# A change to a kernel

A Trainium2 kernel in raw Bass for eight cores. Each change is traced through the code before it is run; then its result is given, and at the end why.

## The inputs

From the reference program:

~~~python
kernel_name = 'mk_seq_postln_d1_jaxref_r8_8a362b'
~~~

The reference program's inputs, by name, type and shape, before any split over the cores:

~~~text
L0_attn_x: float32 [16, 512, 128]
L0_attn_Wq: float32 [128, 128]
L0_attn_bq: float32 [128]
L0_attn_Wk: float32 [128, 128]
L0_attn_bk: float32 [128]
L0_attn_Wv: float32 [128, 128]
L0_attn_bv: float32 [128]
L0_attn_Wo: float32 [128, 128]
L0_attn_bo: float32 [128]
L0_attn_Wks: float32 [128]
L0_attn_bks: float32 []
L0_ffn_gate_w: float32 [8, 128]
L0_ffn_w1: float32 [8, 128, 128]
L0_ffn_w2: float32 [8, 128, 128]
L0_ffn_w3: float32 [8, 128, 128]
L0_ffn_w1s: float32 [1, 128, 128]
L0_ffn_w2s: float32 [1, 128, 128]
L0_ffn_w3s: float32 [1, 128, 128]
~~~

## The kernel

This version passes the check below. Parts that the changes do not touch are left out, as marked.

~~~python
from contextlib import ExitStack
import numpy as np
import concourse.bass as bass
from concourse import mybir
ALU = mybir.AluOpType
ACT = mybir.ActivationFunctionType
F32 = mybir.dt.float32
BF16 = mybir.dt.bfloat16
F32R = mybir.dt.float32r
AX_X = mybir.AxisListType.X
CORES = 8
P = 128
BATCH, T, C = 16, 512, 128
SEQS = BATCH // CORES
HEADS = 16
HS = C // HEADS
KEEP = 64
QB = 64
NBLK = T // QB
NCAND = NBLK - 1
TURNS = SEQS * NBLK
EXPERTS = 8
NE = EXPERTS + 1
HIDDEN = 128
TILES = T // P
UNITS = 2
UT = SEQS * TILES // UNITS
UTOK = UT * P
SCALE = 1.0 / HS ** 0.5
EPS = 1e-5
MASKED = -1e30
KVS = 2 * C + 1
HALVES = 2
SLOTS = HEADS // HALVES
PAIRS = SLOTS // 2
GRP = 4
VW = C + HS
VRING = 3
KRING = 3
SHARED = EXPERTS
ORDER = [SHARED] + list(range(EXPERTS))
N_UP = UNITS * NE
BIG = -MASKED
CONST_PARTS = [("ident", P), ("before", P), ("seen", P), ("future", P), ("future0", P), ("minus_same", P),
               ("slot", KEEP), ("times", QB), ("lower8", EXPERTS * EXPERTS), ("head", SLOTS)]
def shape_constants():
    r = np.arange(P)[:, None]
    c = np.arange(P)[None, :]
    u = r % QB
# ... lines 50 to 62 left out
def post_ln_layer(nc, x, x_t, wq_t, bq, w_kvs, b_kvs, wo_t, bo, gate_t, w1, w3, w2, consts, out):
    gate_dram = nc.dram_tensor("gate_dram", (UNITS, EXPERTS, UTOK), F32, kind="Internal").ap()
    with ExitStack() as ctx:
        def sb(name, shape, dt=F32):
            return ctx.enter_context(nc.sbuf_tensor(name, shape, dt))
        def bank(name):
            return ctx.enter_context(nc.psum_tensor(name, [P, 512], F32))
        def sem(name):
            return ctx.enter_context(nc.semaphore(name))
        table = sb("table", [P, sum(w for _, w in CONST_PARTS)])
        at, tables = 0, {}
# ... lines 74 to 81 left out
        minus_same_bf = sb("minus_same_bf", [P, P], BF16)
# ... lines 83 to 105 left out
        qbd_hl = sb("qbd_hl", [P, SEQS, NBLK, 2, SLOTS, QB], F32R)
        qbd_bf = sb("qbd_bf", [P, SEQS, NBLK, SLOTS, QB], BF16)
        kvs = sb("kvs", [P, SEQS, 2, KVS])
        vals = sb("vals", [P, SEQS, VRING, GRP * VW])
        kt_hi = sb("kt_hi", [P, SEQS, KRING, P], F32R)
        kt_lo = sb("kt_lo", [P, SEQS, KRING, P], F32R)
        kt_bf = sb("kt_bf", [P, SEQS, KRING, P], BF16)
# ... lines 113 to 120 left out
        probs = sb("probs", [P, 2, HEADS, QB])
# ... lines 122 to 133 left out
        x1t = xt_sb
        lmax = sb("lmax", [P, UT])
        lsub = sb("lsub", [P, UT, EXPERTS])
        lexp = sb("lexp", [P, UT, EXPERTS])
        lsum = sb("lsum", [P, UT])
        linv = sb("linv", [P, UT])
        score = sb("score", [P, UT, EXPERTS])
        better = sb("better", [P, UT, EXPERTS, EXPERTS])
        equal = sb("equal", [P, UT, EXPERTS, EXPERTS])
        rank8 = sb("rank8", [P, UT, EXPERTS])
        gate = sb("gate", [P, UT, EXPERTS])
        gate_rows = sb("gate_rows", [EXPERTS, UTOK])
        gate_b = [sb("gate_b", [P, EXPERTS, UTOK]),
                  qbd_bf[:].rearrange("p s k j q -> p (s k j q)").bitcast(F32).rearrange("p (e t) -> p e t", e=EXPERTS)]
        n_in = 2 * NE * HIDDEN
        arrivals = gate_b[0][:].rearrange("p e t -> p (e t)")
        w_in = arrivals[:, 0:n_in].rearrange("p (w e h) -> p w e h", w=2, e=NE)
        xe = kvs[:].rearrange("p s k v -> p (s k v)")[:, 0:2 * UTOK].rearrange("p (b t) -> p b t", b=2)
        halves_of_x = q_hl[:].rearrange("p s k v q -> p s (k v q)").rearrange("p s (w t) -> p s w t", w=2)
        x_hi, x_lo = halves_of_x[:, :, 0, :], halves_of_x[:, :, 1, :]
        silu_g = probs[:, 0].rearrange("p h q -> p (h q)").rearrange("p (b t) -> p b t", t=UTOK)
        hid = probs[:, 1].rearrange("p h q -> p (h q)").rearrange("p (b t) -> p b t", t=UTOK)
        z2 = z1
        y_sb = xn_sb[:].rearrange("p s t c -> p (s t) c").rearrange("p (u j) c -> p u j c", j=UT)
        bank_a = [bank("bank_a0"), bank("bank_a1")]
        bank_b = [bank("bank_b0"), bank("bank_b1")]
        bank_kv = [bank("bank_kv0"), bank("bank_kv1")]
        bank_o = bank("bank_o")
        bank_m = bank("bank_m")
        wq_in, wkvs_in, bias_in, bo_in = sem("wq_in"), sem("wkvs_in"), sem("bias_in"), sem("bo_in")
        spread_bf_in, spread_hl_in = [sem("spread_bf_in0"), sem("spread_bf_in1")], [sem("spread_hl_in0"), sem("spread_hl_in1")]
        table_in, weights_in = sem("table_in"), sem("weights_in")
        xt_in = [sem(f"xt_in{s}") for s in range(SEQS)]
        xn_in = sem("xn_in")
        gate_out = sem("gate_out")
        gate_in = [[sem(f"gate_in{u}_{e}") for e in range(EXPERTS)] for u in range(UNITS)]
        y_out = sem("y_out")
        q_done, kv_done, tp_done, count_done = sem("q_done"), sem("kv_done"), sem("tp_done"), sem("count_done")
        a_done, b_done, o_done, y_done = sem("a_done"), sem("b_done"), sem("o_done"), sem("y_done")
        x1t_done, logit_done, gatet_done = sem("x1t_done"), sem("logit_done"), sem("gatet_done")
        g_done, u_done, ffn_done = sem("g_done"), sem("u_done"), sem("ffn_done")
        q_ready, kt_ready, exp_done = sem("q_ready"), sem("kt_ready"), sem("exp_done")
        qlo_ready, maxmask_ready = sem("qlo_ready"), sem("maxmask_ready")
        bq_row_ready, bq_done, bq_ready = sem("bq_row_ready"), sem("bq_done"), sem("bq_ready")
        bq_in, qbd_zeroed, wq_ready, wkvs_ready = sem("bq_in"), sem("qbd_zeroed"), sem("wq_ready"), sem("wkvs_ready")
        bias_ready, bias_new_zeroed, bias_new_ready = sem("bias_ready"), sem("bias_new_zeroed"), sem("bias_new_ready")
        x1t_ready, lexp_ready, gate_rows_ready = sem("x1t_ready"), sem("lexp_ready"), sem("gate_rows_ready")
        silu_done, x_hi_ready, w_hi_ready = sem("silu_done"), sem("x_hi_ready"), sem("w_hi_ready")
        wo_in = sem("wo_in")
        tables_ready, ones_zeroed = sem("tables_ready"), sem("ones_zeroed")
        qbf_ready, qhi_ready, q_lo_done = sem("qbf_ready"), sem("qhi_ready"), sem("q_lo_done")
        kvs_ready, ties_done, beats_ready = sem("kvs_ready"), sem("ties_done"), sem("beats_ready")
        perm_ready, mask_ready, max_ready = sem("perm_ready"), sem("mask_ready"), sem("max_ready")
        rden_done, attn_ready, z1_ready = sem("rden_done"), sem("attn_ready"), sem("z1_ready")
        stats_done, mv_ready, x1_ready, shift_ready = sem("stats_done"), sem("mv_ready"), sem("x1_ready"), sem("shift_ready")
        gate_step, lsub_ready, gate_ready = sem("gate_step"), sem("lsub_ready"), sem("gate_ready")
        hid_ready, x_lo_ready = sem("hid_ready"), [sem("x_lo_ready0"), sem("x_lo_ready1")]
        z2_ready, stats2_done, mv2_ready, y_ready = sem("z2_ready"), sem("stats2_done"), sem("mv2_ready"), sem("y_ready")
        half_set, vals_zeroed = sem("half_set"), sem("vals_zeroed")
        kt_lo_ready, kt_hi_ready, vals_ready = sem("kt_lo_ready"), sem("kt_hi_ready"), sem("vals_ready")
        weighted, res_ready, w_lo_ready = sem("weighted"), sem("res_ready"), sem("w_lo_ready")
        var_done, rstd_ready = sem("var_done"), sem("rstd_ready")
        var2_done, rstd2_ready, xe_ready = sem("var2_done"), sem("rstd2_ready"), sem("xe_ready")
        N_WEIGHTS = 4
        HALF_ROWS = [slice(P // HALVES * g, P // HALVES * (g + 1)) for g in range(HALVES)]
        FIRST = 2
        SPREAD = 16 * SLOTS
        ZEROING = 3
        W_PIECE = NE // 3
        W_PIECES = [(w, slice(e, e + W_PIECE)) for w in range(2) for e in range(0, NE, W_PIECE)]
        W_HI_AT, W_LO_AT = 7, 8
        BY_POOL = (6,)
        def wait(eng, s, count):
            if count > 0:
                eng.wait_ge(s, count)
        def turn_of(i):
            return i % SEQS, i // SEQS
        def cand_of(k):
            return max(k, 1)
        def nth(s, c):
            return SEQS * (c - 1) + s + 1
        def by_head_dim(ap):
            return ap.rearrange("p (g s d) -> p g d s", g=HALVES, s=SLOTS)
        def in_rows(ap):
            return ap.rearrange("p (g d s) -> p g d s", g=HALVES, s=SLOTS)
        def slot_rows(h):
            return slice(h, P, SLOTS)
        def nth_tile(s, t):
            return SEQS * t + s + 1
        def place(s, t):
            half = TILES // UNITS
            return t // half, half * s + t % half
        def y_bank(s, t):
            return bank_o if (s, t) == (SEQS - 1, TILES - 1) else bank_m
        def mask_of(s, k):
            return mask0[:] if k == 0 else mask[:, s, k - 1, :]
        def banks_of(n):
            return bank_a if n % 2 == 0 else bank_b
        def x_of(n):
            return x1t[:, n // NE, :] if n % NE == 0 else xe[:, n % 2, :]
        block = ctx.enter_context(nc.Block())
        @block.sync
        def _(sp):
            sp.dma_start(xt_sb[:, 0, :], x_t[0]).then_inc(xt_in[0], 16)
            sp.dma_start(wkvs_in_sb[:], w_kvs).then_inc(wkvs_in, 16)
            sp.dma_start(table[:], consts).then_inc(table_in, 16)
            sp.dma_start(xt_sb[:, 1, :], x_t[1]).then_inc(xt_in[1], 16)
            for s in range(SEQS):
                sp.dma_start(xn_sb[:, s], x[s].rearrange("(t p) c -> p t c", p=P)).then_inc(xn_in, 16)
            sp.wait_ge(qbd_zeroed, ZEROING)
            for s in range(SEQS):
                sp.wait_ge(q_ready, s + 1)
                for h in range(SLOTS):
                    sp.dma_start(qbd_bf[slot_rows(h), s, FIRST:NBLK, h, :],
                                 q_bf[slot_rows(h), s, FIRST * QB:T].rearrange("p (k q) -> p k q", q=QB)
                                 ).then_inc(spread_bf_in[s], 16)
                sp.wait_ge(q_lo_done, s + 1)
                for h in range(SLOTS):
                    sp.dma_start(qbd_hl[slot_rows(h), s, FIRST:NBLK, :, h, :].rearrange("p k v q -> p (k v) q").bitcast(F32),
                                 q_hl[slot_rows(h), s, FIRST:NBLK].rearrange("p k v q -> p (k v) q").bitcast(F32)
                                 ).then_inc(spread_hl_in[s], 16)
            sp.dma_start(wo_sb[:], wo_t).then_inc(wo_in, 16)
            for dst, src in [(gate_w[:], gate_t), (w_in[:, 0], w1), (w_in[:, 1], w3), (w2_sb[:], w2)]:
                sp.dma_start(dst, src).then_inc(weights_in, 16)
            for u in range(UNITS):
                sp.wait_ge(gate_rows_ready, u + 1)
                sp.dma_start(gate_dram[u], gate_rows[:]).then_inc(gate_out, 16)
                sp.wait_ge(gate_out, 16 * u + 16)
                if u == 0:
                    sp.wait_ge(w_lo_ready, len(W_PIECES))
                else:
                    sp.wait_ge(a_done, HALVES * TURNS)
                for e in range(EXPERTS):
                    sp.dma_start(gate_b[u][:, e, :], gate_dram[u, e].partition_broadcast(P)).then_inc(gate_in[u][e], 16)
            half = TILES // UNITS
            for u in range(UNITS):
                sp.wait_ge(y_ready, u + 1)
                for s in range(SEQS):
                    sp.dma_start(out[s].rearrange("(t p) c -> p t c", p=P)[:, half * u:half * (u + 1), :],
                                 y_sb[:, u, half * s:half * (s + 1), :]).then_inc(y_out, 16)
            sp.wait_ge(y_out, 16 * UNITS * SEQS)
        @block.gpsimd
        def _(pool):
            pool.memset(minus_half[:], -0.5).then_inc(half_set, 1)
            pool.memset(eps[:], EPS).then_inc(half_set, 1)
            pool.memset(too_many[:], -(KEEP - 0.5) * BIG).then_inc(half_set, 1)
            pool.memset(vals[:], 0.0).then_inc(vals_zeroed, 1)
            pool.memset(qbd_hl[:, 0, FIRST:NBLK].bitcast(F32), 0.0).then_inc(qbd_zeroed, 1)
            pool.memset(qbd_hl[:, 1, FIRST:NBLK - 3].bitcast(F32), 0.0).then_inc(qbd_zeroed, 1)
            pool.wait_ge(half_set, 3)
            pool.wait_ge(vals_zeroed, 1)
            def spread_lo(s):
                shape = [P, FIRST, SLOTS, QB]
                pool.tensor_tensor(
                    qbd_hl[:, s, 0:FIRST, 1], q_hl[:, s, 0:FIRST, 1].unsqueeze(2).to_broadcast(shape),
                    tables["head"].unsqueeze(1).unsqueeze(3).to_broadcast(shape), ALU.mult).then_inc(qlo_ready, 1)
            def chosen(s, c):
                pool.wait_ge(beats_ready, nth(s, c))
                wait(pool, kv_done, nth(s, c) - 1 if c > 1 else s)
                pool.tensor_scalar(perm[:], tables["slot"], wins[:], None, ALU.is_equal).then_inc(perm_ready, 1)
            def max_less_mask(i):
                s, k = turn_of(i)
                if k > 0:
                    pool.wait_ge(mask_ready, nth(s, k))
                for g in range(HALVES):
                    pool.wait_ge(max_ready, HALVES * i + g + 1)
                    wait(pool, b_done, HALVES * (i - 2) + g + 1 if i > 1 else 0)
                    pool.tensor_tensor(maxmask[:, i % 2, g], rowmax[:, i % 2, g].unsqueeze(2).to_broadcast([P, PAIRS, P]),
                                       mask_of(s, k).unsqueeze(1).to_broadcast([P, PAIRS, P]), ALU.add).then_inc(maxmask_ready, 1)
            def spread_values(s, c):
                pool.wait_ge(kvs_ready, nth(s, c))
                wait(pool, o_done, SEQS * (c - VRING) + s + 1 if c > VRING else 0)
                pool.tensor_copy(
                    vals[:, s, c % VRING].rearrange("p (j w) -> p j w", w=VW)[:, :, 0:C].rearrange(
                        "p j (g m) -> p j g m", g=GRP)[:, :, :, 0:HS],
                    kvs[:, s, c % 2, C:2 * C].rearrange("p (g j i) -> p j g i", g=GRP, j=GRP)).then_inc(vals_ready, 1)
            def weigh(i):
                pool.wait_ge(exp_done, HALVES * i + 2)
                e = probs[0:QB, i % 2]
                pool.tensor_tensor(e, e, tables["times"][0:QB, :].unsqueeze(1).to_broadcast([QB, HEADS, QB]),
                                   ALU.mult).then_inc(weighted, 1)
            def inverse_deviation(u, sets, moments_ready, per_unit, added, ready):
                pool.wait_ge(moments_ready, per_unit * (u + 1))
                if sets == 0:
                    wait(pool, x1_ready, u)
                pool.tensor_tensor(var[:, sets], mv[:, sets, :, 1], eps[:], ALU.add).then_inc(added, 1)
                pool.wait_ge(added, u + 1)
                pool.tensor_tensor(rstd[:, sets], var[:, sets], minus_half[:], ALU.pow).then_inc(ready, 1)
            def scale_x(n):
                u, e = n // NE, n % NE
                if e == 0:
                    return
                pool.wait_ge(gate_in[u][ORDER[e]], 16)
                if n == 1:
                    pool.wait_ge(beats_ready, nth(SEQS - 1, NCAND))
                    pool.wait_ge(tp_done, nth(SEQS - 1, NCAND))
                wait(pool, x_lo_ready[n % 2], n // 2)
                pool.tensor_tensor(x_of(n), x1t[:, u, :], gate_b[u][:, ORDER[e], :], ALU.mult).then_inc(xe_ready, 1)
            def lower_x(n):
                pool.wait_ge(x_hi_ready, n + 1)
                pool.tensor_tensor(x_lo[:, n % 2, :], x_of(n), x_hi[:, n % 2, :], ALU.subtract).then_inc(x_lo_ready[n % 2], 1)
            pool.wait_ge(table_in, 16)
            def begin(s):
                pool.wait_ge(q_lo_done, s + 1)
                spread_lo(s)
                spread_values(s, 1)
            begin(0)
            for i in range(TURNS + 2):
# ... lines 342 to 373 left out
        def _(pe):
            def mm(out_, lhs, rhs, start=True, stop=True):
                return pe.matmul(out_, lhs, rhs, start=start, stop=stop, skip_group_check=True)
            m_read = [q_lo_done, 0]
            def use_bank_m(reader, count_after):
                wait(pe, *m_read)
                m_read[:] = reader, count_after
            def turn_bq():
                pe.wait_ge(bq_row_ready, 2)
                mm(bank_o[:, 0:1], bq_row[:], ones_row[:]).then_inc(bq_done, 1)
            def queries(s):
                pe.wait_ge(xt_in[s], 16)
                use_bank_m(q_lo_done, s + 1)
                mm(bank_m[:], wq_sb[:], xt_sb[:, s, :]).then_inc(q_done, 1)
            def project(s, c):
                if c == 1:
                    pe.wait_ge(xt_in[s], 16)
                    mm(bank_kv[s][:, 0:KVS], xt_sb[:, s, 0:P], wkvs_sb[:]).then_inc(kv_done, 1)
                    return
                pe.wait_ge(mask_ready, nth(s, c - 1))
                mm(bank_kv[s][KEEP:P, 0:KVS], xt_sb[:, s, QB * c:QB * (c + 1)], wkvs_sb[:])
                pe.wait_ge(perm_ready, nth(s, c - 1))
                mm(bank_kv[s][0:KEEP, 0:KVS], perm[:], kvs[:, s, (c - 1) % 2, :]).then_inc(kv_done, 1)
            def turn(s, c):
                pe.wait_ge(kvs_ready, nth(s, c))
                pe.transpose(bank_kv[s][:, 3 * P:4 * P], kvs[:, s, c % 2, 2 * C:KVS].to_broadcast([P, P]), ident)
                use_bank_m(kt_lo_ready, nth(s, c))
                pe.transpose(bank_m[:, 0:P], kvs[:, s, c % 2, 0:C], ident).then_inc(tp_done, 1)
            def count(s, c):
                pe.wait_ge(beats_ready, nth(s, c))
                mm(bank_kv[s][:, 3 * P:4 * P], seen_bf[:], beats[:], stop=False)
                mm(bank_kv[s][:, 3 * P:4 * P], ident_bf[:], future_bf[:], start=False).then_inc(count_done, 1)
            def logits_a(i):
                s, k = turn_of(i)
                c = cand_of(k)
                if k < FIRST:
                    pe.wait_ge(qbf_ready, s + 1)
                else:
                    pe.wait_ge(spread_bf_in[s], SPREAD)
                pe.wait_ge(kt_ready, nth(s, c))
                if k > 0:
                    pe.wait_ge(mask_ready, nth(s, k))
                for g in range(HALVES):
                    wait(pe, max_ready, HALVES * (i - 1) + g + 1 if i else 0)
                    rows = HALF_ROWS[g]
                    mm(bank_a[g][:], minus_same_bf[rows, :], mask_of(s, k)[rows, :].unsqueeze(1).to_broadcast([P // HALVES, PAIRS, P]),
                       stop=False)
                for p in range(PAIRS):
                    for g in range(HALVES):
                        rows = HALF_ROWS[g]
                        last = mm(bank_a[g][:, p * P:(p + 1) * P],
                                  qbd_bf[rows, s, k, 2 * p:2 * p + 2, :].rearrange("p h q -> p (h q)"),
                                  kt_bf[rows, s, c % KRING, :], start=False, stop=p == PAIRS - 1)
                        if p == PAIRS - 1:
                            last.then_inc(a_done, 1)
            def logits_b(i):
                s, k = turn_of(i)
                c = cand_of(k)
                if k < FIRST:
                    pe.wait_ge(qhi_ready, s + 1)
                    pe.wait_ge(qlo_ready, s + 1)
                else:
                    pe.wait_ge(spread_hl_in[s], SPREAD)
                pe.wait_ge(kt_lo_ready, nth(s, c))
                for n, (k_, v) in enumerate(((kt_hi, 0), (kt_hi, 1), (kt_lo, 0))):
                    for g in range(HALVES):
                        if n == 0:
                            wait(pe, exp_done, HALVES * (i - 1) + g + 1 if i else 0)
                        rows = HALF_ROWS[g]
                        mm(bank_b[g][:], k_[rows, s, c % KRING, :], qbd_hl[rows, s, k, v].rearrange("p h q -> p (h q)"),
                           start=n == 0, stop=False)
                for g in range(HALVES):
                    pe.wait_ge(maxmask_ready, HALVES * i + g + 1)
                    for p in range(PAIRS):
                        last = mm(bank_b[g][:, p * P:(p + 1) * P],
                                  maxmask[:, i % 2, g, p], negid_bf[:],
                                  start=False, stop=p == PAIRS - 1)
                    last.then_inc(b_done, 1)
            def values(i):
                s, k = turn_of(i)
                c = cand_of(k)
                wait(pe, attn_ready, i)
                pe.wait_ge(vals_ready, nth(s, c))
                pe.wait_ge(exp_done, HALVES * i + 2)
                if k == 0:
                    pe.wait_ge(weighted, s + 1)
                for col in range(2):
                    for j in range(GRP):
                        for g in range(GRP):
                            rows = slice(32 * g, 32 * g + 32)
                            lhs = ones_head[:, j, :] if col else vals[:, s, c % VRING, C * j + 32 * g:C * j + 32 * g + 32]
                            last = mm(bank_o[rows, QB * col:QB * (col + 1)], lhs, probs[:, i % 2, GRP * g + j, :],
                                      start=col == 0 and j == 0, stop=j == GRP - 1)
                last.then_inc(o_done, 1)
            def project_out(s, t):
                n = nth_tile(s, t)
                pe.wait_ge(attn_ready, SEQS * (2 * t + 1) + s + 1)
                if n == 1:
                    pe.wait_ge(wo_in, 16)
                if n < SEQS * TILES:
                    use_bank_m(z1_ready, n)
                mm(y_bank(s, t)[:, 0:C], attn[:, s].rearrange("p k q -> p (k q)"), wo_sb[:]).then_inc(y_done, 1)
            def turn_x1(u):
                pe.wait_ge(x1_ready, u + 1)
                use_bank_m(x1t_ready, u + 1)
                for t in range(UT):
                    last = pe.transpose(bank_m[:, t * P:(t + 1) * P], x1[:, u, t, :], ident)
                last.then_inc(x1t_done, 1)
            def gate_logits(u):
                use_bank_m(lsub_ready, u + 1)
                for t in range(UT):
                    last = mm(bank_m[:, EXPERTS * t:EXPERTS * (t + 1)], x1t[:, u, t * P:(t + 1) * P], gate_w[:])
                last.then_inc(logit_done, 1)
            def turn_gates(u):
                pe.wait_ge(gate_ready, u + 1)
                use_bank_m(gate_rows_ready, u + 1)
                for t in range(UT):
                    last = pe.transpose(bank_m[0:EXPERTS, t * P:(t + 1) * P], gate[:, t, :], ident)
                last.then_inc(gatet_done, 1)
            def up(n):
                e = ORDER[n % NE]
                if n == 0:
                    pe.wait_ge(max_ready, HALVES * TURNS)
                    pe.wait_ge(w_lo_ready, len(W_PIECES))
                elif n == 1:
                    pe.wait_ge(exp_done, HALVES * TURNS)
                else:
                    pe.wait_ge(hid_ready, n - 1)
                pe.wait_ge(x_lo_ready[n % 2], n // 2 + 1)
                hi, lo = x_hi[:, n % 2, :], x_lo[:, n % 2, :]
                for w, (bank_, done) in enumerate(zip(banks_of(n), (g_done, u_done))):
                    mm(bank_[:], w_hi[:, w, e, :], hi, stop=False)
                    mm(bank_[:], w_hi[:, w, e, :], lo, start=False, stop=False)
                    mm(bank_[:], w_lo[:, w, e, :], hi, start=False).then_inc(done, 1)
            def down(n):
                u, e = n // NE, n % NE
                pe.wait_ge(hid_ready, n + 1)
                if e == 0:
                    pe.wait_ge(mask_ready, nth(SEQS - 1, NCAND))
                    pe.wait_ge(kt_lo_ready, nth(SEQS - 1, NCAND))
                for t in range(UT):
                    last = mm(bank_kv[u][:, t * C:(t + 1) * C], hid[:, n % 2, t * P:(t + 1) * P], w2_sb[:, ORDER[e], :],
                              start=e == 0 and t == 0, stop=e == NE - 1)
                if e == NE - 1:
                    last.then_inc(ffn_done, 1)
            turn_bq()
            pe.wait_ge(wq_ready, 1)
            queries(0)
            pe.wait_ge(wkvs_ready, 2)
            for s in range(SEQS):
                project(s, 1)
            pe.wait_ge(table_in, 16)
            turn(0, 1)
            pe.wait_ge(tables_ready, 1)
            for i in range(TURNS + 2):
                s, k = turn_of(i)
                s1, k1 = turn_of(i - 1)
                if 1 <= i and k1 + 2 <= NCAND:
                    turn(s1, k1 + 2)
                if i < TURNS:
                    logits_a(i)
                if i == 0:
                    queries(1)
                if i < TURNS and k < NCAND:
                    count(s, k + 1)
                if i == 13:
                    gate_logits(0)
                if 1 <= i <= TURNS:
                    logits_b(i - 1)
                if i >= 4 and turn_of(i - 4)[1] % 2 == 1:
                    project_out(turn_of(i - 4)[0], turn_of(i - 4)[1] // 2)
                if i == 14:
                    turn_gates(0)
                if i == 0:
                    turn(1, 1)
                if i < TURNS and k + 2 <= NCAND:
                    project(s, k + 2)
                if i == TURNS:
                    up(0)
                if i >= 2:
                    values(i - 2)
# ... lines 555 to 570 left out
        def _(act):
            act.dma_start(bq_in_row[:], bq.rearrange("c o -> o c")).then_inc(bq_in, 16)
            act.dma_start(wq_in_sb[:], wq_t).then_inc(wq_in, 16)
            act.dma_start(bias_k_in[:], b_kvs[:, 0:C].to_broadcast([P, C])).then_inc(bias_in, 16)
            act.dma_start(bias_all[:, C:KVS], b_kvs[:, C:KVS].to_broadcast([P, KVS - C])).then_inc(bias_in, 16)
            act.dma_start(bo_sb[:], bo.to_broadcast([P, C])).then_inc(bo_in, 16)
            act.wait_ge(half_set, 3)
            act.activation(warm[:], eps[:], ACT.Exp)
# ... lines 579 to 584 left out
            def queries(s):
                act.wait_ge(q_done, s + 1)
                act.activation(q_bf[:, s], bank_m[:], ACT.Identity, bias=bq_sb[:])
                act.activation(q_hl[:, s, :, 0, :], bank_m[:].rearrange("p (k q) -> p k q", q=QB), ACT.Identity,
                               bias=bq_sb[:]).then_inc(q_ready, 1)
            def keys(s, c):
                act.wait_ge(tp_done, nth(s, c))
                if c > KRING:
                    act.wait_ge(b_done, HALVES * (SEQS * (c - KRING) + s + 1))
                act.activation(kt_hi[:, s, c % KRING, :], bank_m[:, 0:P], ACT.Copy).then_inc(kt_hi_ready, 1)
                act.activation(kt_bf[:, s, c % KRING, :], bank_m[:, 0:P], ACT.Copy).then_inc(kt_ready, 1)
            def masks(s, c):
                act.wait_ge(count_done, nth(s, c))
                act.activation(mask[:, s, c - 1, :], bank_kv[s][:, 3 * P:4 * P], ACT.Relu, bias=too_many[:],
                               scale=BIG).then_inc(mask_ready, 1)
            def exps(i, g):
                act.wait_ge(b_done, HALVES * i + g + 1)
                act.activation(probs[:, i % 2, SLOTS * g:SLOTS * (g + 1)].rearrange("p h q -> p (h q)"),
                               bank_b[g][:], ACT.Exp, scale=SCALE).then_inc(exp_done, 1)
            def norm1(u):
                act.wait_ge(shift_ready, u + 1)
                act.wait_ge(rstd_ready, u + 1)
                for t in range(UT):
                    last = act.activation(x1[:, u, t, :], z1[:, u, t, :], ACT.Identity, bias=shift[:, t:t + 1],
                                          scale=rstd[:, 0, t:t + 1])
                last.then_inc(x1_ready, 1)
            def copy_x1t(u):
                act.wait_ge(x1t_done, u + 1)
                act.wait_ge(kv_done, nth(SEQS - 1, NCAND))
                act.activation(x1t[:, u], bank_m[:], ACT.Copy).then_inc(x1t_ready, 1)
            def exp_gates(u):
                act.wait_ge(lsub_ready, u + 1)
                act.activation(lexp[:], lsub[:], ACT.Exp).then_inc(lexp_ready, 1)
            def copy_gates(u):
                act.wait_ge(gatet_done, u + 1)
                wait(act, gate_out, 16 * u)
                act.activation(gate_rows[:], bank_m[0:EXPERTS, :], ACT.Copy).then_inc(gate_rows_ready, 1)
            def upper_x(n):
                if n < 2:
                    act.wait_ge(qhi_ready, SEQS)
                    act.wait_ge(qlo_ready, SEQS)
                    act.wait_ge(spread_hl_in[n], SPREAD)
                    act.wait_ge(b_done, HALVES * SEQS * FIRST)
                wait(act, u_done, n - 1)
                if n % NE:
                    act.wait_ge(xe_ready, n - n // NE)
                else:
                    act.wait_ge(x1t_ready, n // NE + 1)
                act.activation(x_hi[:, n % 2, :], x_of(n), ACT.Copy).then_inc(x_hi_ready, 1)
            def silu(n):
                act.wait_ge(g_done, n + 1)
                if n < 2:
                    act.wait_ge(o_done, TURNS - 1)
                wait(act, hid_ready, n - 1)
                act.activation(silu_g[:, n % 2], banks_of(n)[0][:], ACT.Silu).then_inc(silu_done, 1)
            queries(0)
# ... lines 641 to 680 left out
        def _(dve):
# ... lines 682 to 686 left out
            dve.tensor_copy(in_rows(bq_row[:]), by_head_dim(bq_in_row[:])).then_inc(bq_row_ready, 1)
            dve.memset(qbd_hl[:, 1, NBLK - 3:NBLK].bitcast(F32), 0.0).then_inc(qbd_zeroed, 1)
            dve.wait_ge(bq_done, 1)
            dve.tensor_copy(bq_sb[:], bank_o[:, 0:1]).then_inc(bq_ready, 1)
# ... lines 691 to 698 left out
            dve.tensor_copy(minus_same_bf[:], tables["minus_same"])
            dve.tensor_scalar(mask0[:], tables["future0"], BIG, None, ALU.mult).then_inc(tables_ready, 1)
            def spread(from_, to, done):
                shape = [P, FIRST, SLOTS, QB]
                dve.tensor_tensor(to, from_.unsqueeze(2).to_broadcast(shape),
                                  tables["head"].unsqueeze(1).unsqueeze(3).to_broadcast(shape), ALU.mult).then_inc(done, 1)
            def spread_bf(s):
                spread(q_bf[:, s, 0:FIRST * QB].rearrange("p (k q) -> p k q", q=QB), qbd_bf[:, s, 0:FIRST], qbf_ready)
            def spread_hi(s):
                spread(q_hl[:, s, 0:FIRST, 0], qbd_hl[:, s, 0:FIRST, 0], qhi_ready)
            def split_q(s):
                dve.wait_ge(q_ready, s + 1)
                dve.scalar_tensor_tensor(q_hl[:, s, :, 1, :], bank_m[:].rearrange("p (k q) -> p k q", q=QB), bq_sb[:],
                                         q_hl[:, s, :, 0, :], ALU.add, ALU.subtract).then_inc(q_lo_done, 1)
            def split_keys(s, c):
                dve.wait_ge(kt_hi_ready, nth(s, c))
                dve.wait_ge(kt_ready, nth(s, c))
                dve.tensor_tensor(kt_lo[:, s, c % KRING, :], bank_m[:, 0:P], kt_hi[:, s, c % KRING, :],
                                  ALU.subtract).then_inc(kt_lo_ready, 1)
            def candidates(s, c):
                dve.wait_ge(kv_done, nth(s, c))
                if c > 2:
                    dve.wait_ge(vals_ready, nth(s, c - 2))
                bias = bias_all if c == 1 else bias_new
                if c == 2 and s == 0:
                    dve.wait_ge(bias_new_ready, 1)
                dve.tensor_tensor(kvs[:, s, c % 2, :], bank_kv[s][:, 0:KVS], bias[:], ALU.add).then_inc(kvs_ready, 1)
            def ranks(s, c):
                dve.wait_ge(tp_done, nth(s, c))
                own = kvs[:, s, c % 2, 2 * C:KVS]
                others = bank_kv[s][:, 3 * P:4 * P]
                dve.scalar_tensor_tensor(ties[:], others, own, tables["before"], ALU.is_equal, ALU.mult).then_inc(ties_done, 1)
                dve.wait_ge(ties_done, nth(s, c))
                wait(dve, count_done, nth(s, c) - 1)
                wait(dve, perm_ready, min(nth(s, c) - 1, SEQS * (NCAND - 1)))
                dve.scalar_tensor_tensor(beats[:], others, own, ties[:], ALU.is_lt, ALU.add,
                                         accum_out=wins[:]).then_inc(beats_ready, 1)
            def maxima(i):
                wait(dve, maxmask_ready, HALVES * (i - 1))
                for g in range(HALVES):
                    dve.wait_ge(a_done, HALVES * i + g + 1)
                    dve.tensor_reduce(rowmax[:, i % 2, g], bank_a[g][:].rearrange("p (a j) -> p a j", a=PAIRS),
                                      AX_X, ALU.max).then_inc(max_ready, 1)
            def normalise(i):
                s, k = turn_of(i)
                dve.wait_ge(o_done, i + 1)
                dve.reciprocal(rden[:], bank_o[:, QB:2 * QB]).then_inc(rden_done, 1)
                dve.wait_ge(rden_done, i + 1)
                if k >= 2 and k % 2 == 0:
                    dve.wait_ge(y_done, nth_tile(s, k // 2 - 1))
                dve.tensor_tensor(attn[:, s, k % 2, :], bank_o[:, 0:QB], rden[:], ALU.mult).then_inc(attn_ready, 1)
            def residual(s, t):
                u, j = place(s, t)
                n = nth_tile(s, t)
                dve.wait_ge(y_done, n)
                if t == 0:
                    dve.wait_ge(res_ready, s + 1)
                dve.tensor_tensor(z1[:, u, j, :], y_bank(s, t)[:, 0:C], xn_sb[:, s, t, :], ALU.add).then_inc(z1_ready, 1)
            def tile_moments(s, t):
                u, j = place(s, t)
                n = nth_tile(s, t)
                dve.wait_ge(z1_ready, n)
                if s == 0 and t == TILES // UNITS:
                    dve.wait_ge(shift_ready, 1)
                dve.bn_stats(stats[:, 0, j, :], z1[:, u, j, :]).then_inc(stats_done, 1)
                dve.wait_ge(stats_done, n)
                dve.bn_aggr(mv[:, 0, j, :], stats[:, 0, j, :]).then_inc(mv_ready, 1)
            def shift1(u):
                dve.wait_ge(rstd_ready, u + 1)
                wait(dve, x1_ready, u)
                dve.scalar_tensor_tensor(shift[:], mv[:, 0, :, 0], -1.0, rstd[:, 0], ALU.mult, ALU.mult).then_inc(shift_ready, 1)
            def norm2_moments(u):
                dve.wait_ge(ffn_done, u + 1)
                dve.tensor_tensor(z2[:, u], bank_kv[u][:].rearrange("p (t c) -> p t c", c=C), x1[:, u], ALU.add).then_inc(z2_ready, 1)
                dve.wait_ge(z2_ready, u + 1)
                for t in range(UT):
                    dve.bn_stats(stats[:, 1, t, :], z2[:, u, t, :]).then_inc(stats2_done, 1)
                dve.wait_ge(stats2_done, UT * (u + 1))
                for t in range(UT):
                    last = dve.bn_aggr(mv[:, 1, t, :], stats[:, 1, t, :])
                last.then_inc(mv2_ready, 1)
            def norm2(u):
                dve.wait_ge(rstd2_ready, u + 1)
                for t in range(UT):
                    last = dve.tensor_scalar(y_sb[:, u, t, :], z2[:, u, t, :], mv[:, 1, t, 0:1], rstd[:, 1, t:t + 1],
                                             ALU.subtract, ALU.mult)
                last.then_inc(y_ready, 1)
            over_e = [P, UT, EXPERTS]
            over_ee = [P, UT, EXPERTS, EXPERTS]
            GATE_STEPS = 9
            def gates_shift(u):
                logits = bank_m[:, 0:UT * EXPERTS].rearrange("p (t e) -> p t e", e=EXPERTS)
                dve.wait_ge(logit_done, u + 1)
                dve.tensor_reduce(lmax[:], logits, AX_X, ALU.max).then_inc(gate_step, 1)
                dve.wait_ge(gate_step, GATE_STEPS * u + 1)
                dve.tensor_tensor(lsub[:], logits, lmax[:].unsqueeze(2).to_broadcast(over_e),
                                  ALU.subtract).then_inc(lsub_ready, 1)
            def gate_chain(u, ins, at_):
                ins.then_inc(gate_step, 1)
                dve.wait_ge(gate_step, GATE_STEPS * u + at_)
            def pairs_of_scores():
                return score[:].unsqueeze(2).to_broadcast(over_ee), score[:].unsqueeze(3).to_broadcast(over_ee)
            def gates_softmax(u):
                dve.wait_ge(lexp_ready, u + 1)
                gate_chain(u, dve.tensor_reduce(lsum[:], lexp[:], AX_X, ALU.add), 2)
                gate_chain(u, dve.reciprocal(linv[:], lsum[:]), 3)
                gate_chain(u, dve.tensor_tensor(score[:], lexp[:], linv[:].unsqueeze(2).to_broadcast(over_e), ALU.mult), 4)
                other, own = pairs_of_scores()
                gate_chain(u, dve.tensor_tensor(equal[:], other, own, ALU.is_equal), 5)
                ee = equal[:].rearrange("p t e f -> p t (e f)")
                gate_chain(u, dve.tensor_tensor(ee, ee, tables["lower8"].unsqueeze(1).to_broadcast(
                    [P, UT, EXPERTS ** 2]), ALU.mult), 6)
            def gates_choose(u):
                other, own = pairs_of_scores()
                gate_chain(u, dve.tensor_tensor(better[:], other, own, ALU.is_gt), 7)
                gate_chain(u, dve.tensor_tensor(better[:], better[:], equal[:], ALU.add), 8)
                gate_chain(u, dve.tensor_reduce(rank8[:], better[:], AX_X, ALU.add), 9)
                dve.scalar_tensor_tensor(gate[:], rank8[:], 1.5, score[:], ALU.is_lt, ALU.mult).then_inc(gate_ready, 1)
            def lower_x(n):
                dve.wait_ge(x_hi_ready, n + 1)
                dve.tensor_tensor(x_lo[:, n % 2, :], x_of(n), x_hi[:, n % 2, :], ALU.subtract).then_inc(x_lo_ready[n % 2], 1)
            def hidden(n):
                dve.wait_ge(silu_done, n + 1)
                dve.wait_ge(u_done, n + 1)
                dve.tensor_tensor(hid[:, n % 2, :], silu_g[:, n % 2], banks_of(n)[1][:], ALU.mult).then_inc(hid_ready, 1)
# ... lines 824 to 888 left out
def kernel(**inputs):
# ... lines 890 to 909 left out
    for core in range(CORES):
# ... lines 911 to 913 left out
    args = [nc.dram_tensor(n, v.shape, mybir.dt.from_np(v.dtype), kind="ExternalInput").ap() for n, v in maps[0].items()]
    args.append(nc.dram_tensor("out_y", (SEQS, T, C), F32, kind="ExternalOutput").ap())
# ... lines 916 to 919 left out
~~~

## The check

Each version is built for the chip and then run in the instruction-level simulator with its race detector on. The run must end, and the outputs must be finite and agree with the reference within bounds. A version can fail by a data race, a semaphore race, a deadlock, NaN or inf, wrong values, a read of memory that it has not written, or a refusal by the build. The simulator fills memory that was never written with NaN and refuses most reads of bytes that still belong to an earlier tile. The race detector takes semaphore waits and drains, with what follows from them, as order. Queue order serves between TensorE's matmuls and transposes, except in the row-tile case below; on another engine it does not order a compute instruction's write after an earlier compute instruction's read, whatever the distance. It also counts as data races, when nothing orders them, two engines on one PSUM bank and 32-partition quadrant, reads included; two matmuls from different row tiles of one tiling mode into one bank and quadrant; and two Pool instructions in which different Q7 cores both read or both write the same 16 partitions, the cores being counted from each operand's start partition. A wait on an engine's compute instruction covers its earlier compute instructions. Most reads of SBUF or PSUM bytes last written under another tensor's name are refused, padding included.

## Change 1, to the kernel above

~~~diff
--- before.py
+++ after.py
@@ -31,9 +31,10 @@
 MASKED = -1e30
 KVS = 2 * C + 1
 HALVES = 2
-SLOTS = HEADS // HALVES
-PAIRS = SLOTS // 2
 GRP = 4
+SLOTS = HEADS // GRP
+PER_BANK = HEADS // HALVES
+PAIRS = PER_BANK // 2
 VW = C + HS
 VRING = 3
 KRING = 3
@@ -143,12 +144,11 @@
         rank8 = sb("rank8", [P, UT, EXPERTS])
         gate = sb("gate", [P, UT, EXPERTS])
         gate_rows = sb("gate_rows", [EXPERTS, UTOK])
-        gate_b = [sb("gate_b", [P, EXPERTS, UTOK]),
-                  qbd_bf[:].rearrange("p s k j q -> p (s k j q)").bitcast(F32).rearrange("p (e t) -> p e t", e=EXPERTS)]
+        gate_b = [sb("gate_b0", [P, EXPERTS, UTOK]), sb("gate_b1", [P, EXPERTS, UTOK])]
         n_in = 2 * NE * HIDDEN
         arrivals = gate_b[0][:].rearrange("p e t -> p (e t)")
         w_in = arrivals[:, 0:n_in].rearrange("p (w e h) -> p w e h", w=2, e=NE)
-        xe = kvs[:].rearrange("p s k v -> p (s k v)")[:, 0:2 * UTOK].rearrange("p (b t) -> p b t", b=2)
+        xe = sb("xe", [P, 2, UTOK])
         halves_of_x = q_hl[:].rearrange("p s k v q -> p s (k v q)").rearrange("p s (w t) -> p s w t", w=2)
         x_hi, x_lo = halves_of_x[:, :, 0, :], halves_of_x[:, :, 1, :]
         silu_g = probs[:, 0].rearrange("p h q -> p (h q)").rearrange("p (b t) -> p b t", t=UTOK)
@@ -170,6 +170,7 @@
         y_out = sem("y_out")
         q_done, kv_done, tp_done, count_done = sem("q_done"), sem("kv_done"), sem("tp_done"), sem("count_done")
         a_done, b_done, o_done, y_done = sem("a_done"), sem("b_done"), sem("o_done"), sem("y_done")
+        tiles_done = sem("tiles_done")
         x1t_done, logit_done, gatet_done = sem("x1t_done"), sem("logit_done"), sem("gatet_done")
         g_done, u_done, ffn_done = sem("g_done"), sem("u_done"), sem("ffn_done")
         q_ready, kt_ready, exp_done = sem("q_ready"), sem("kt_ready"), sem("exp_done")
@@ -195,7 +196,8 @@
         var_done, rstd_ready = sem("var_done"), sem("rstd_ready")
         var2_done, rstd2_ready, xe_ready = sem("var2_done"), sem("rstd2_ready"), sem("xe_ready")
         N_WEIGHTS = 4
-        HALF_ROWS = [slice(P // HALVES * g, P // HALVES * (g + 1)) for g in range(HALVES)]
+        GROUP = P // GRP
+        GROUP_ROWS = [slice(GROUP * g, GROUP * (g + 1)) for g in range(GRP)]
         FIRST = 2
         SPREAD = 16 * SLOTS
         ZEROING = 3
@@ -213,9 +215,9 @@
         def nth(s, c):
             return SEQS * (c - 1) + s + 1
         def by_head_dim(ap):
-            return ap.rearrange("p (g s d) -> p g d s", g=HALVES, s=SLOTS)
+            return ap.rearrange("p (g s d) -> p g d s", g=GRP, s=SLOTS)
         def in_rows(ap):
-            return ap.rearrange("p (g d s) -> p g d s", g=HALVES, s=SLOTS)
+            return ap.rearrange("p (g d s) -> p g d s", g=GRP, s=SLOTS)
         def slot_rows(h):
             return slice(h, P, SLOTS)
         def nth_tile(s, t):
@@ -261,8 +263,6 @@
                 sp.wait_ge(gate_out, 16 * u + 16)
                 if u == 0:
                     sp.wait_ge(w_lo_ready, len(W_PIECES))
-                else:
-                    sp.wait_ge(a_done, HALVES * TURNS)
                 for e in range(EXPERTS):
                     sp.dma_start(gate_b[u][:, e, :], gate_dram[u, e].partition_broadcast(P)).then_inc(gate_in[u][e], 16)
             half = TILES // UNITS
@@ -324,9 +324,6 @@
                 if e == 0:
                     return
                 pool.wait_ge(gate_in[u][ORDER[e]], 16)
-                if n == 1:
-                    pool.wait_ge(beats_ready, nth(SEQS - 1, NCAND))
-                    pool.wait_ge(tp_done, nth(SEQS - 1, NCAND))
                 wait(pool, x_lo_ready[n % 2], n // 2)
                 pool.tensor_tensor(x_of(n), x1t[:, u, :], gate_b[u][:, ORDER[e], :], ALU.mult).then_inc(xe_ready, 1)
             def lower_x(n):
@@ -403,45 +400,63 @@
                 pe.wait_ge(beats_ready, nth(s, c))
                 mm(bank_kv[s][:, 3 * P:4 * P], seen_bf[:], beats[:], stop=False)
                 mm(bank_kv[s][:, 3 * P:4 * P], ident_bf[:], future_bf[:], start=False).then_inc(count_done, 1)
-            def logits_a(i):
+            def ready_for_a(i):
                 s, k = turn_of(i)
-                c = cand_of(k)
                 if k < FIRST:
                     pe.wait_ge(qbf_ready, s + 1)
                 else:
                     pe.wait_ge(spread_bf_in[s], SPREAD)
-                pe.wait_ge(kt_ready, nth(s, c))
+                pe.wait_ge(kt_ready, nth(s, cand_of(k)))
                 if k > 0:
                     pe.wait_ge(mask_ready, nth(s, k))
-                for g in range(HALVES):
-                    wait(pe, max_ready, HALVES * (i - 1) + g + 1 if i else 0)
-                    rows = HALF_ROWS[g]
-                    mm(bank_a[g][:], minus_same_bf[rows, :], mask_of(s, k)[rows, :].unsqueeze(1).to_broadcast([P // HALVES, PAIRS, P]),
-                       stop=False)
-                for p in range(PAIRS):
-                    for g in range(HALVES):
-                        rows = HALF_ROWS[g]
-                        last = mm(bank_a[g][:, p * P:(p + 1) * P],
-                                  qbd_bf[rows, s, k, 2 * p:2 * p + 2, :].rearrange("p h q -> p (h q)"),
-                                  kt_bf[rows, s, c % KRING, :], start=False, stop=p == PAIRS - 1)
-                        if p == PAIRS - 1:
-                            last.then_inc(a_done, 1)
-            def logits_b(i):
+                wait(pe, max_ready, HALVES * i)
+            def ready_for_b(i):
                 s, k = turn_of(i)
-                c = cand_of(k)
                 if k < FIRST:
                     pe.wait_ge(qhi_ready, s + 1)
                     pe.wait_ge(qlo_ready, s + 1)
                 else:
                     pe.wait_ge(spread_hl_in[s], SPREAD)
-                pe.wait_ge(kt_lo_ready, nth(s, c))
-                for n, (k_, v) in enumerate(((kt_hi, 0), (kt_hi, 1), (kt_lo, 0))):
-                    for g in range(HALVES):
-                        if n == 0:
-                            wait(pe, exp_done, HALVES * (i - 1) + g + 1 if i else 0)
-                        rows = HALF_ROWS[g]
-                        mm(bank_b[g][:], k_[rows, s, c % KRING, :], qbd_hl[rows, s, k, v].rearrange("p h q -> p (h q)"),
-                           start=n == 0, stop=False)
+                pe.wait_ge(kt_lo_ready, nth(s, cand_of(k)))
+                wait(pe, exp_done, HALVES * i)
+            def step_a(i, g, n, first):
+                s, k = turn_of(i)
+                rows, half = GROUP_ROWS[g], g // 2
+                if n == 0:
+                    return mm(bank_a[half][:], minus_same_bf[rows, :], mask_of(s, k)[rows, :].unsqueeze(1).to_broadcast([GROUP, PAIRS, P]),
+                              start=first, stop=False)
+                p = n - 1
+                at_ = P * (2 * (g % 2) + p)
+                return mm(bank_a[half][:, at_:at_ + P], qbd_bf[rows, s, k, 2 * p:2 * p + 2, :].rearrange("p h q -> p (h q)"),
+                          kt_bf[rows, s, cand_of(k) % KRING, :], start=False, stop=not first)
+            def step_b(i, g, n, first):
+                s, k = turn_of(i)
+                rows, half = GROUP_ROWS[g], g // 2
+                k_, v = ((kt_hi, 0), (kt_hi, 1), (kt_lo, 0))[n]
+                return mm(bank_b[half][:, SLOTS * QB * (g % 2):SLOTS * QB * (g % 2 + 1)], k_[rows, s, cand_of(k) % KRING, :],
+                          qbd_hl[rows, s, k, v].rearrange("p h q -> p (h q)"), start=first and n == 0, stop=False)
+            def logits(a, b, between):
+                if a is not None:
+                    ready_for_a(a)
+                if b is not None:
+                    ready_for_b(b)
+                for first, of_b, of_a in ((True, (0, 2), (1, 3)), (False, (1, 3), (0, 2))):
+                    if not first:
+                        between()
+                    for n in range(3):
+                        for g in of_b:
+                            if b is not None:
+                                last = step_b(b, g, n, first)
+                                if n == 2 and first:
+                                    last.then_inc(tiles_done, 1)
+                        for g in of_a:
+                            if a is not None:
+                                last = step_a(a, g, n, first)
+                                if n == 2 and not first:
+                                    last.then_inc(a_done, 1)
+                                if n == 2 and first:
+                                    last.then_inc(tiles_done, 1)
+            def subtract_maxima(i):
                 for g in range(HALVES):
                     pe.wait_ge(maxmask_ready, HALVES * i + g + 1)
                     for p in range(PAIRS):
@@ -530,16 +545,18 @@
                 s1, k1 = turn_of(i - 1)
                 if 1 <= i and k1 + 2 <= NCAND:
                     turn(s1, k1 + 2)
-                if i < TURNS:
-                    logits_a(i)
+                if i <= TURNS:
+                    def between():
+                        if k < NCAND:
+                            count(s, k + 1)
+                        pe.wait_ge(tiles_done, HALVES + 2 * HALVES * i if i < TURNS else 2 * HALVES * TURNS)
+                    logits(i if i < TURNS else None, i - 1 if i else None, between)
                 if i == 0:
                     queries(1)
-                if i < TURNS and k < NCAND:
-                    count(s, k + 1)
                 if i == 13:
                     gate_logits(0)
                 if 1 <= i <= TURNS:
-                    logits_b(i - 1)
+                    subtract_maxima(i - 1)
                 if i >= 4 and turn_of(i - 4)[1] % 2 == 1:
                     project_out(turn_of(i - 4)[0], turn_of(i - 4)[1] // 2)
                 if i == 14:
@@ -599,7 +616,7 @@
                                scale=BIG).then_inc(mask_ready, 1)
             def exps(i, g):
                 act.wait_ge(b_done, HALVES * i + g + 1)
-                act.activation(probs[:, i % 2, SLOTS * g:SLOTS * (g + 1)].rearrange("p h q -> p (h q)"),
+                act.activation(probs[:, i % 2, PER_BANK * g:PER_BANK * (g + 1)].rearrange("p h q -> p (h q)"),
                                bank_b[g][:], ACT.Exp, scale=SCALE).then_inc(exp_done, 1)
             def norm1(u):
                 act.wait_ge(shift_ready, u + 1)
~~~

### Trace

1. The diff, hunk by hunk.
 - Constants: `SLOTS` 8 to 4; new `PER_BANK` = 8; `PAIRS` stays 4.
 - `gate_b`: now two own buffers; the second no longer lies on `qbd_bf`. `xe` gets its own buffer and leaves `kvs`.
 - New semaphore `tiles_done`.
 - `HALF_ROWS` (64 rows) becomes `GROUP_ROWS` (four slices of 32).
 - `by_head_dim`, `in_rows`: g=4, s=4.
 - SP: the `a_done` wait for u=1 goes. Pool: the `beats_ready`/`tp_done` waits at n=1 go.
 - PE: `logits_a`/`logits_b` become `logits`, two phases with `between()`, then `subtract_maxima`. `count` moves between the phases.
 - `exps`: slice by `PER_BANK`.

2. Space. `qbd_hl` goes from 64 to 32 KiB per partition and `qbd_bf` from 16 to 8. The new `gate_b1` is 8·512·4 = 16 KiB and `xe` 2·512·4 = 4 KiB. The net is 20 KiB less.

3. Head layout. `in_rows` puts head 4g+s, dim d at row 32g+4d+s. `slot_rows(h)` is rows h, h+4, …, which are exactly the rows with s = h; within 32 rows each slot has 8 rows = HS. In `step_b`, column 256·(g%2)+64·slot of `bank_b[g//2]` is head 8·(g//2)+4·(g%2)+slot = 4g+slot. `exps` copies 512 columns to `probs` heads 8·half onward, and `values` reads `GRP * g + j`. These agree. In `step_a`, `at_` = 128·(2·(g%2)+p) is pair 2·(g%2)+p, the order `maxima` reduces and `subtract_maxima` uses. The body of the "head" table is in `shape_constants`, left out; its width follows `SLOTS`.

4. The spread DMAs. `for h in range(SLOTS)` now issues 4, and `SPREAD = 16 * SLOTS` = 64 matches 4·16. Each moves 32 partitions in steps of 4, distinct elements. The printed zeroing still covers sequence 0 blocks 2–7 and sequence 1 blocks 2–4 and 5–7; `ZEROING` 3 matches three increments. The zeroing of `qbd_bf` is in left-out lines.

5. Does the mask term survive the halving of the rows? One 64-row matmul per bank was issued before. Now groups 2·half and 2·half+1 each contract 32 rows over the whole bank, and their sum is the same 64 rows 64·half to 64·half+63. Arithmetic closes whatever the table holds.

6. Written bits in `bank_a`. Phase 1 handles groups 1 and 3: n=0 has `start=first` True, covers all 512 columns, and sets every bit. n=1,2 accumulate at columns 256 and 384. Phase 2 handles groups 0 and 2 with start False throughout: the n=0 mask part adds on the whole bank, then columns 0 and 128. Right.

7. Written bits in `bank_b`. Phase 1 groups 0 and 2: n=0 starts, clears the bank's bits in all four quadrants (output is 128 partitions), writes columns 0–255; n=1,2 add. Phase 2 groups 1 and 3: no start, bits of columns 256–511 clear, so n=0 overwrites and n=1,2 add. The Trainium skill's PSUM page states this idiom: `first_mm` only on the first matmul of the bank, later groups on disjoint columns. Then `subtract_maxima` adds over set bits. Right.

8. Do two row tiles meet in one bank? Phase 1 has row tile 0 in `bank_b0`, 2 in `bank_b1`, 1 in `bank_a0`, 3 in `bank_a1`: four banks, four tiles. Phase 2 swaps: 1 in `bank_b0`, 0 in `bank_a0`, and so on, so each bank changes its tile and needs a wait. `pe.wait_ge(tiles_done, HALVES + 2 * HALVES * i ...)` must cover all of phase 1. Counts: i=0 has only a, 2 increments, wait 2. i=1 adds 4, wait 6. i=8: 2+32 = 34, wait 34. i=15: 62, wait 62. i=16 has only b: 64, wait 4·16 = 64. Each wait is for the total issued so far, with the increment on each tile's last matmul. No partial count can satisfy it.

9. Across turns. `bank_a0` ends turn i in tile 0 and begins turn i+1 in tile 1; `wait(pe, max_ready, HALVES * i)` stands before, and `max_ready` follows `a_done`. `bank_b0` ends in tile 1, then the full-row subtraction, then tile 0; `exp_done` ≥ 2·b stands before. The full-row matmuls after 32-row ones are another tiling mode, so that pair is ordered by queue order. `up(0)` and `up(1)` wait for the final `max_ready` and `exp_done`.

10. `a_done`. Incremented at `n == 2 and not first` by group 0 then group 2: `bank_a0` then `bank_a1`, matching `HALVES * i + g + 1`. Group 1's part lies before the `tiles_done` wait, hence complete.

11. Removed waits. `a_done` ≥ 32 guarded the overwriting of `qbd_bf`, and the Pool pair guarded `kvs`. Do they order anything else? `gate_b1` is first written by the DMAs and read after `gate_in[1][e]` ≥ 16. `xe` is first written by `scale_x` and read after `xe_ready`; its reuse waits for `x_lo_ready[n % 2]`, which follows `x_hi_ready`. `x1t` is reached through `gate_in`, whose chain begins at `x1t`. `gate_b[0]` still holds `w_in`, and its wait on `w_lo_ready` remains.

12. Key rings. `keys` waits for `b_done` of turn SEQS·(c−3)+s before it overwrites; both a and b of that turn come before this increment. For `turn(s1, k1+2)` at step i the needed `b_done` is of turn i−3, issued at step i−2. No cycle.

13. Earlier waits: can PE now stand still? `ready_for_b(i-1)` comes before phase 1 of a(i). It needs `exp_done` ≥ 2(i−1), from turn i−2, subtracted at step i−1. At i=1 and 2 it needs `qhi_ready`, `qlo_ready` and `kt_lo_ready` of sequences 0 and 1. Pool's `begin(0)` is before its loop; the place of `spread_hi` in the DVE loop is left out.

14. The moved `count`. At step i, a(i) now completes only after `beats_ready` ≥ nth(s,k+1). If DVE issues `maxima(i)` before `ranks(s, k+1)`, a cycle arises. For k ≥ 1 the candidate k+1 is turned at step i−1 by `turn(s1, k1 + 2)`, so its transposed scores have been available since the step before `maxima(i)`. `ranks` also waits for `count_done` and `perm_ready` of the previous candidate, both needed by `project` at step i−1 and so met. At i=0 `turn(0, 1)` is before the loop; at i=1 `turn(1, 1)` is in step 0. The DVE issue order itself is in left-out lines, so the cycle is possible on no printed line.

15. Legality. Row starts 0, 32, 64, 96 are the tile positions that the Trainium skill's TensorE page names; outputs are at most 512 fp32 columns. The float32r matmuls now contract 32 rows with 256 moving columns, operands unchanged in dtype. Pool and Vector operands keep their rank.

16. Forecast. Layout, written bits, semaphore totals and freed aliases all close. The riskiest new access is the second row tile entering `bank_a` and `bank_b`, closed by the `tiles_done` wait in `between`. The remaining doubt is the unseen DVE order around `count`, a possible deadlock, ranked below a pass.

Verdict before the run: it passes the check (chance of passing: 77 in 100).

### Result

The version passed the check. It also gave the right result on a Trainium2 chip.

## Why change 1 passed

A near version failed with a data race:

~~~text
PsumBankConflict: PSUM bank conflict (core 0): PE WRITE(bank_a0) and the earlier PE WRITE(bank_a0) both use PSUM bank 0, partitions 0-31, and nothing orders them: the earlier instruction is PE instruction #11 and engine PE is only synchronized with PE instructions through #6. PSUM collision: two Tensor Engine matmuls from different row tiles (stationary operands at SBUF partitions 32 and 0, tiling mode 32x128) write the same PSUM bank quadrant (partitions 0-127 and 0-127) without ordering. The PE array runs different row tiles of one tiling mode concurrently; on trn2 this is NRT error 1004 (PSUM_COLLISION) at 4 or more fp32 columns per matmul and silently wrong sums at 1-2 columns.
[cut]
~~~

From that version to this one:

~~~diff
--- before.py
+++ after.py
@@ -171,4 +171,5 @@
         q_done, kv_done, tp_done, count_done = sem("q_done"), sem("kv_done"), sem("tp_done"), sem("count_done")
         a_done, b_done, o_done, y_done = sem("a_done"), sem("b_done"), sem("o_done"), sem("y_done")
+        tiles_done = sem("tiles_done")
         x1t_done, logit_done, gatet_done = sem("x1t_done"), sem("logit_done"), sem("gatet_done")
         g_done, u_done, ffn_done = sem("g_done"), sem("u_done"), sem("ffn_done")
@@ -435,5 +436,5 @@
                 return mm(bank_b[half][:, SLOTS * QB * (g % 2):SLOTS * QB * (g % 2 + 1)], k_[rows, s, cand_of(k) % KRING, :],
                           qbd_hl[rows, s, k, v].rearrange("p h q -> p (h q)"), start=first and n == 0, stop=False)
-            def logits(a, b):
+            def logits(a, b, between):
                 if a is not None:
                     ready_for_a(a)
@@ -441,8 +442,12 @@
                     ready_for_b(b)
                 for first, of_b, of_a in ((True, (0, 2), (1, 3)), (False, (1, 3), (0, 2))):
+                    if not first:
+                        between()
                     for n in range(3):
                         for g in of_b:
                             if b is not None:
-                                step_b(b, g, n, first)
+                                last = step_b(b, g, n, first)
+                                if n == 2 and first:
+                                    last.then_inc(tiles_done, 1)
                         for g in of_a:
                             if a is not None:
@@ -450,4 +455,6 @@
                                 if n == 2 and not first:
                                     last.then_inc(a_done, 1)
+                                if n == 2 and first:
+                                    last.then_inc(tiles_done, 1)
             def subtract_maxima(i):
                 for g in range(HALVES):
@@ -540,9 +547,11 @@
                     turn(s1, k1 + 2)
                 if i <= TURNS:
-                    logits(i if i < TURNS else None, i - 1 if i else None)
+                    def between():
+                        if k < NCAND:
+                            count(s, k + 1)
+                        pe.wait_ge(tiles_done, HALVES + 2 * HALVES * i if i < TURNS else 2 * HALVES * TURNS)
+                    logits(i if i < TURNS else None, i - 1 if i else None, between)
                 if i == 0:
                     queries(1)
-                if i < TURNS and k < NCAND:
-                    count(s, k + 1)
                 if i == 13:
                     gate_logits(0)
~~~

The riskiest place is the hand-over of each logits bank between row tiles. In phase 1 `bank_a0` is written from rows 32–63 (group 1) and in phase 2 from rows 0–31 (group 0), both in 32-row tiling. The message states the rule: the array runs different row tiles of one tiling mode concurrently, so two of them in one bank and quadrant need an order that the queue does not give. The PSUM page agrees.

`pe.wait_ge(tiles_done, ...)` in `between()` gives it. Each phase-1 group increments on its last matmul, so turn 0 reaches 2, turn 1 reaches 6, turn 15 reaches 62 and the final pass 64. Each wait asks for every increment issued so far.

The near version lacked the semaphore, its increments and this wait. Its message names two PE writes of `bank_a0`, stationary operands at partitions 32 and 0, tiling mode 32x128, with nothing ordering them: likely group 1's matmuls and then group 0's in the first turn.

Between turns `wait(pe, max_ready, HALVES * i)` and `wait(pe, exp_done, HALVES * i)` separate the tiles. The start flags also hold: `first_mm` falls on the first matmul in each bank, and the later group of `bank_b` uses other columns.

The trace in hindsight. The forecast was right. Step 8 decided it: it paired the row tiles with the banks and recounted the `tiles_done` totals correctly; step 9 closed the hand-over between turns.

Step 14 is too broad where it says the previous candidate's `count_done` and `perm_ready` are "both needed by `project` at step i−1". `project` waits for `perm_ready` itself, and needs `count_done` through `masks`, which waits for it before raising `mask_ready`. At i=13 the sentence is false, since `if i < TURNS and k + 2 <= NCAND` issues no `project` after step 11. The waits of `ranks(1, 7)` are met otherwise: `count(0, 7)` is issued in step 12, and the `perm_ready` wait is capped at 12, which `project` already needed in step 11.

Steps 13 and 14 left the DVE order open, and step 4 the zeroing of `qbd_bf`, all in left-out lines. The pass settles these in the simulator, and the correct chip run agrees.

To carry over. When a contraction is split into smaller row tiles of one tiling mode that accumulate in one PSUM bank and quadrant, check that a wait which covers each earlier tile's last matmul, or an explicit drain, stands before the bank changes row tile, with a semaphore's total recounted for the first, middle and last turns.
